# A change to a kernel

A Trainium2 kernel in raw Bass. Each change is traced through the code before it is run; then its result is given, and at the end why.

## The inputs

The reference program's inputs, by name, type and shape:

~~~text
x: float32 [8, 256, 512]
cond_2048: float32 [8, 512]
L0_cond_W_emb: float32 [512, 1024]
L0_cond_b_emb: float32 [1024]
L0_cond_g_norm: float32 [512]
L0_cond_W_qkv: float32 [512, 1536]
L0_cond_g_q: float32 [32]
L0_cond_g_k: float32 [32]
L0_cond_W_out: float32 [512, 512]
L0_ffn_norm_w: float32 [512]
L0_ffn_gate_w: float32 [32, 512]
L0_ffn_w13: float32 [32, 512, 512]
L0_ffn_w2: float32 [32, 256, 512]
L0_ffn_shared_gate_w: float32 [512, 256]
L0_ffn_shared_up_w: float32 [512, 256]
L0_ffn_shared_down_w: float32 [256, 512]
~~~

## The kernel

This version passes the check below. Parts that the changes do not touch are left out, as marked.

~~~python
from contextlib import ExitStack
import concourse.bass as bass
from concourse import mybir
F32 = mybir.dt.float32
I32 = mybir.dt.int32
U32 = mybir.dt.uint32
ALU = mybir.AluOpType
ACT = mybir.ActivationFunctionType
AX_X = mybir.AxisListType.X
P = 128
NB, SEQ, D = 8, 256, 512
KC = D // P
HEADS, DH = 16, 32
# ... lines 14 to 21 stand in the diff
CH = CAP // P
SH = NTOK // CAP
W1N, W2N = KC * 2 * I, IC * D
WN = W1N + W2N
# ... lines 26 to 43 stand in the diff
        return not first
    if off == 1:
        return not last
# ... lines 47 to 54 stand in the diff
    eng.wait_ge(sem, value)
def adaln_moe_kernel(nc, x, cond, W_emb, b_emb, g_norm, W_qkv, g_q, g_k, W_out, norm_w, gate_w, w13, w2,
                     w_gate, w_up, w_down, out):
    xn_d = nc.dram_tensor("xn_scratch", [NTOK, D], F32).ap()
    tab_d = nc.dram_tensor("slot_table", [E * CAP, 1], I32).ap()
    eo_d = nc.dram_tensor("expert_rows", [NTOK + E * CAP, D], F32).ap()
# ... lines 61 to 64 left out
    with ExitStack() as ctx:
        def sb(name, shape, dt=F32):
            return ctx.enter_context(nc.sbuf_tensor(name, shape, dt))
        def pb(name, shape):
            return ctx.enter_context(nc.psum_tensor(name, shape, F32))
        def sem(name):
            return ctx.enter_context(nc.semaphore(name))
        x_all = sb("x_all", [P, NT, D])
        wqkv = sb("wqkv", [P, KC, 3 * D])
        wout = sb("wout", [P, KC, D])
# ... lines 75 to 83 left out
        gqk = sb("gqk", [P, 3])
        nw = sb("nw", [P, D])
        gate_rows = sb("gate_rows", [E, D])
        gateT = sb("gateT", [P, KC, E])
        ident = sb("ident", [P, P])
# ... lines 89 to 92 left out
        zeros_f = sb("zeros_f", [P, 2, D])
        zeros_i = sb("zeros_i", [P, P], I32)
        xsq = sb("xsq", [P, D])
        ssx = sb("ssx", [P, 2])
        rsx = sb("rsx", [P, 2])
        xs = sb("xs", [P, 2, D])
        xmT = sb("xmT", [P, 2, KC, P])
        sq = sb("sq", [P, D])
        ss = sb("ss", [P, HEADS])
        rs = sb("rs", [P, HEADS])
        eps_x, eps_h, eps_kq = sb("eps_x", [P, 1]), sb("eps_h", [P, 1]), sb("eps_kq", [P, HEADS])
        minus_half = sb("minus_half", [P, HEADS])
# ... lines 105 to 118 stand in the diff
        xn = sb("xn", [P, 2, D])
        xnT = sb("xnT", [P, KC, P])
        lg = sb("lg", [P, NT, E])
        top8 = sb("top8", [P, NT, 8])
# ... lines 123 to 128 left out
        onehot = probs[:, :, :, :].rearrange("p a i n -> p (a i n)").rearrange("p (t k e) -> p t k e", t=NT, k=TOPK)
# ... lines 130 to 147 left out
        xrows = wqkv[:, :, 0:D]
        xTs = sb("xTs", [P, KC, P])
        sg = sb("sg", [P, I])
        hid = sb("hid", [P, I])
        hidT = sb("hidT", [P, IC, P])
        orow = sb("orow", [P, D])
# ... lines 154 to 160 stand in the diff
        psG1 = psS[:, 0, 0, :, :].rearrange("p a n -> p (a n)")
        psXT = psS[:, 0, 1, :, :].rearrange("p a (c n) -> p (a c) n", n=P)
        psG2 = psS[:, 1, 0, :, :].rearrange("p a n -> p (a n)")
        psHT = psS[:, 1, 1, 0, :].rearrange("p (c n) -> p c n", n=P)
        x_loaded = sem("x_loaded")
        emb_loaded, wemb_loaded, wqkv_loaded, wout_loaded = (sem(f"{n}_loaded") for n in ("emb", "wemb", "wqkv", "wout"))
        small_loaded, gate_loaded = sem("small_loaded"), sem("gate_loaded")
        zeros_set, ident_raw, consts_ready, table_cleared = sem("zeros_set"), sem("ident_raw"), sem("consts_ready"), sem("table_cleared")
        embT_ps, embT_sb, ss_ps, ss_added, mod_step, mod_ready = (sem(n) for n in ("embT_ps", "embT_sb", "ss_ps", "ss_added", "mod_step", "mod_ready"))
# ... lines 170 to 179 stand in the diff
        rows_in = [sem(f"rows_in{c}") for c in range(CH)]
        idx_copied, w_loaded = sem("idx_copied"), sem("w_loaded")
        xt_done, xTs_ready, g1_done, sg_ready, hid_ready, ht_done, hidT_ready, g2_done, orow_ready, orow_stored, orow_free = (
            sem(n) for n in ("xt_done", "xTs_ready", "g1_done", "sg_ready", "hid_ready", "ht_done", "hidT_ready", "g2_done", "orow_ready", "orow_stored", "orow_free"))
        slot_copied, acc_step, acc_done = sem("slot_copied"), sem("acc_step"), sem("acc_done")
        rows_c_in = [sem(f"rows_c_in{a}") for a in range(2)]
        rows_s_in = [sem(f"rows_s_in{a}") for a in range(2)]
        out_stored = sem("out_stored")
        eo_zeroed, pool_passed, xn_free = sem("eo_zeroed"), sem("pool_passed"), sem("xn_free")
        x_eps, h_eps, kq_eps = sem("x_eps"), sem("h_eps"), sem("kq_eps")
        ws_loaded, eo_complete, gqk_ready, scat_copied, slots_ready, cnt_step, w_step = (
            sem(n) for n in ("ws_loaded", "eo_complete", "gqk_ready", "scat_copied", "slots_ready", "cnt_step", "w_step"))
        block = ctx.enter_context(nc.Block())
        def batches(eng, body):
            body(0, True, False, False)
            with eng.Fori(1, NB - 2) as b:
# ... lines 196 to 205 left out
        def steps_of(eng, j, e):
            if e is None:
                return j * CH - 1, j * CH, CH
            before = eng.value_load(meta[0:1, e, 0:1], min_val=SH * CH - 1, max_val=(SH + E) * CH)
            return before, before + 1, eng.value_load(meta[0:1, e, 1:2], min_val=2, max_val=CH)
        def n_kq(b):
            return 4 * b
        @block.sync
        def _(sp):
            sp.dma_start(x_all[:, 0:TPB, :], x_t[0:TPB].rearrange("t p d -> p t d")).then_inc(x_loaded, 16)
# ... lines 216 to 218 left out
            sp.dma_start(wout[:, :, :], W_out.rearrange("(k p) n -> p k n", p=P)).then_inc(wout_loaded, 16)
            for b in range(1, NB):
                sp.wait_ge(x_loaded, 16 * b)
                sp.dma_start(x_all[:, TPB * b:TPB * (b + 1), :],
                             x_t[TPB * b:TPB * (b + 1)].rearrange("t p d -> p t d")).then_inc(x_loaded, 16)
# ... lines 224 to 254 left out
            def body(j, e, fetch):
                before, s, n = steps_of(sp, j, e)
# ... lines 257 to 287 left out
            def finish(i, more):
                for a in range(2):
                    sp.wait_ge(acc_done, 2 * i + a + 1)
                    sp.dma_start(out_t[2 * i + a], x_all[:, 2 * i + a, :]).then_inc(out_stored, 16)
# ... lines 292 to 298 left out
        def _(pool):
            def pool_wait(sem, value):
                wait(pool, sem, value)
                if not isinstance(value, int):
                    pool.sem_inc(pool_passed, 1)
            pool.memset(zeros_i[:, :], 0).then_inc(zeros_set, 1)
            pool.memset(zeros_f[:, :, :], 0.0).then_inc(zeros_set, 1)
            pool.memset(ident[:, :], 0.0).then_inc(ident_raw, 1)
# ... lines 307 to 311 left out
            pool_wait(ident_raw, 5)
            pool.affine_select(out=ident[:, :], in_=ident[:, :], compare_op=ALU.not_equal, fill=1.0, base=0,
                               pattern=[[-1, P]], channel_multiplier=1).then_inc(consts_ready, 1)
            pool.affine_select(out=tri[:, :], in_=ones[:, :], compare_op=ALU.is_ge, fill=0.0, base=-1,
                               pattern=[[1, P]], channel_multiplier=-1).then_inc(consts_ready, 1)
            pool.dma_start(bemb[:, :], b_emb.rearrange("(k p) -> p k", p=P),
# ... lines 318 to 324 stand in the diff
            pool.dma_start(gate_rows[:, :], gate_w).then_inc(gate_loaded, 16)
            pool_wait(zeros_set, 2)
            pool.dma_start(tab_d.rearrange("(p n) a -> p (n a)", p=P), zeros_i[:, :]).then_inc(table_cleared, 16)
            def rsqrt(out, squares, width, plus_eps, eps_added, done, n):
                pool_wait(done, n)
                pool.tensor_scalar(plus_eps[:, :], squares, width * EPS, None, ALU.add).then_inc(eps_added, 1)
                pool_wait(eps_added, n + 1)
                pool.tensor_tensor(out, plus_eps[:, :], minus_half[:, 0:plus_eps.shape[1]], ALU.pow).then_inc(done, 1)
            def input_rs(b, t):
                tile = TPB * b + t
                pool_wait(xsq_done, tile + 1)
                pool_wait(xs_ready, tile - 1)
                rsqrt(rsx[:, t:t + 1], ssx[:, t:t + 1], D, eps_x, x_eps, rsx_done, tile)
            def product_rs(kind, b, t):
                tile = TPB * b + t
                if kind == "op":
                    pool_wait(hsq_done, tile + 1)
                    pool_wait(xn_ready, tile - 1)
                    rsqrt(rsh[:, t:t + 1], ssh[:, t:t + 1], D, eps_h, h_eps, rsh_done, tile)
                elif kind != "v":
                    n = n_kq(b) + KQ_ORDER[kind, t]
                    pool_wait(kq_ss, n + 1)
                    pool_wait(kq_hat, n)
                    rsqrt(rs[:, :], ss[:, :], DH, eps_kq, kq_eps, kq_rs, n)
# ... lines 349 to 358 stand in the diff
                        product_rs(kind, b + off, t)
# ... lines 360 to 366 stand in the diff
                        pool_wait(xt_done, (j - 1) * CH + c + 1)
                    pool.dma_start(xrows[:, c, :], xn_t[j * CH + c]).then_inc(rows_in[c], 16)
            pool_wait(xn_stored, 16 * NT)
            shared_rows(0)
            shared_rows(1)
            pool_wait(scat_ready, 1)
            pool_wait(table_cleared, 16)
            GROUP = 4
            with pool.Fori(0, NT // GROUP) as i:
                pool.tensor_copy(scat_cur[:, :, :], scat_i[:, bass.ds(i * GROUP, GROUP), :]).then_inc(scat_copied, 1)
                pool.tensor_copy(tok_cur[:, :], tok_id[:, bass.ds(i * GROUP, GROUP)]).then_inc(scat_copied, 1)
                pool_wait(scat_copied, 2 * i + 2)
# ... lines 379 to 384 left out
                pool_wait(scattered, 16 * GROUP * TOPK * (i + 1))
# ... lines 386 to 388 left out
            def gather(e):
                pool_wait(rows_in[CH - 1], 16 * (SH + e))
                pool.tensor_copy(idx_cur[:, :], idx_all[:, bass.ds(e * CH, CH)]).then_inc(idx_copied, 1)
                pool_wait(idx_copied, e + 1)
# ... lines 393 to 396 left out
                before = pool.value_load(meta[0:1, e, 0:1], min_val=SH * CH - 1, max_val=(SH + E) * CH)
                for c in range(CH):
                    pool_wait(xt_done, (prev + c + 2) if c < 2 else before + 1)
# ... lines 400 to 402 left out
            pool_wait(idx_ready, 1)
            pool_wait(meta_ready, 1)
# ... lines 405 to 407 left out
            pool_wait(eo_complete, 1)
            def gather_slots(i, a, tile):
                if i is not None:
                    pool_wait(acc_done, 2 * i + a + 1)
                pool.tensor_copy(slot_cur[:, a, :], slot_i[:, tile, :]).then_inc(slot_copied, 1)
                pool_wait(slot_copied, tile + 1)
# ... lines 414 to 423 left out
        def _(pe):
            def transposes(dst, src, k=KC, rows=P, width=P):
                for i in range(k):
                    last = pe.transpose(dst[:, i, 0:rows], src[:, i * width:(i + 1) * width], ident[0:rows, 0:rows])
                return last
            pe.wait_ge(consts_ready, 2)
            pe.wait_ge(emb_loaded, 16)
            transposes(psP[:, 0, :, :], emb[:, :], rows=NB).then_inc(embT_ps, 1)
            pe.wait_ge(gate_loaded, 16)
            transposes(psP[:, 1, :, :], gate_rows[:, :], rows=E).then_inc(gateT_ps, 1)
            pe.wait_ge(embT_sb, 1)
            pe.wait_ge(wemb_loaded, 16)
            for j in range(2 * KC):
                for k in range(KC):
                    mm = pe.matmul(psF[:, j * NB:(j + 1) * NB], wemb[:, k, j * P:(j + 1) * P], embT[:, k, :],
# ... lines 439 to 475 stand in the diff
                    for k in range(KC):
                        mm = pe.matmul(psP[:, bank, 0, 0:E], xnT[:, k, :], gateT[:, k, :], start=(k == 0), stop=(k == KC - 1))
                    mm.then_inc(rt_ps, 1)
            def product(lhsT, rhs):
                for k in range(KC):
                    mm = pe.matmul(psF[:, :], lhsT[:, k, :], rhs[:, k, :], start=(k == 0), stop=(k == KC - 1))
                return mm
            def big(task, b, psF_free):
                kind, off, t = task
                tile = TPB * (b + off) + t
# ... lines 486 to 493 stand in the diff
                    product(xmT[:, t, :, :], wqkv[:, :, j * D:(j + 1) * D]).then_inc(v_ps if kind == "v" else kq_ps, 1)
            def psF_copied(b, u, first, last):
                while True:
                    u -= 1
# ... lines 498 to 541 stand in the diff
                        big(BIG[u], b, psF_copied(b, u, first, last))
                scores(b, 0)
                for u in range(UNITS):
                    n = UNITS * b + u
                    if u + 1 < UNITS:
# ... lines 547 to 550 left out
                    else:
                        transposed_probs(u)
                        product_of(u)
# ... lines 554 to 577 stand in the diff
                for c in range(KC):
                    mm = pe.matmul(psG1, xTs[:, c, :], w[:, c * 2 * I:(c + 1) * 2 * I], start=(c == 0), stop=(c == KC - 1))
                mm.then_inc(g1_done, 1)
# ... lines 581 to 583 left out
            def step_down(k, w):
# ... lines 585 to 588 left out
                for c in range(IC):
                    mm = pe.matmul(psG2, hidT[:, c, :], w[:, W1N + c * D:W1N + (c + 1) * D], start=(c == 0), stop=(c == IC - 1))
                mm.then_inc(g2_done, 1)
# ... lines 592 to 594 left out
            def expert(j, e, last):
                before, s, n = steps_of(pe, j, e)
# ... lines 597 to 640 left out
            pe.matmul(psO[:, :], ones[:, :], mask[:, :, :].rearrange("p t e -> p (t e)"), start=True, stop=True).then_inc(pos_ps, 1)
# ... lines 642 to 645 left out
            pe.transpose(psP[:, 0, 0, :], tab_f[:, :], ident[:, :]).then_inc(tabT_ps, 1)
# ... lines 647 to 652 left out
        def _(act):
            def input_square(b, t):
                tile = TPB * b + t
                wait(act, x_loaded, 16 * (b + 1))
                wait(act, rsx_done, tile - 1)
                wait(act, xsq_done, tile)
                act.activation(xsq[:, :], x_all[:, tile, :], ACT.Square, accum_out=ssx[:, t:t + 1]).then_inc(xsq_done, 1)
            def product_read(kind, b, t):
# ... lines 661 to 691 stand in the diff
            act.activation(embT[:, :, :], psP[:, 0, :, 0:NB], ACT.Copy).then_inc(embT_sb, 1)
            act.wait_ge(gateT_ps, 1)
# ... lines 694 to 718 stand in the diff
                        product_read(kind, b + off, t)
                exps(0)
                for u in range(UNITS):
                    if u == 0:
                        exps(u + 1)
                        product_task(u)
                        probs_read(u)
                    else:
                        probs_read(u)
                        if u + 1 < UNITS:
                            exps(u + 1)
                        product_task(u)
                    for kind, off, t, bank in SMALL[u]:
                        if exists(b, off, first, last, before_last):
                            small_read(kind, b + off, t, bank)
# ... lines 734 to 742 stand in the diff
                act.wait_ge(xt_done, k + 1)
                act.activation(xTs[:, :, :], psXT, ACT.Copy).then_inc(xTs_ready, 1)
            def step(k, more=True):
# ... lines 746 to 749 left out
            def expert(j, e, last):
                before, s, n = steps_of(act, j, e)
                step(s)
                if e is None:
                    for c in range(1, CH):
                        step(s + c, not (last and c == CH - 1))
# ... lines 756 to 776 left out
        def _(dve):
            def input_scale(b, t):
                tile = TPB * b + t
                wait(dve, rsx_done, tile + 1)
                wait(dve, xT_ps, tile - 1)
# ... lines 782 to 806 stand in the diff
                    wait(dve, xT_ps, tile + 1)
                    for k in range(KC):
# ... lines 809 to 823 stand in the diff
            dve.tensor_scalar(gnorm[:, :], gnorm[:, :], float(D) ** 0.5, None, ALU.mult).then_inc(mod_step, 1)
            dve.wait_ge(ss_added, 1)
            dve.wait_ge(mod_step, 1)
            dve.scalar_tensor_tensor(out=scale_m[:, :, :], in0=ss_emb[:, 0:KC, :].rearrange("p k b -> p b k"), scalar=1.0,
                                     in1=gnorm[:, :].unsqueeze(1).to_broadcast([P, NB, KC]),
                                     op0=ALU.add, op1=ALU.mult).then_inc(mod_ready, 1)
            dve.tensor_copy(shift_m[:, :, :], ss_emb[:, KC:2 * KC, :].rearrange("p k b -> p b k")).then_inc(mod_ready, 1)
            dve.tensor_scalar(nw[:, :], nw[:, :], float(D) ** 0.5, None, ALU.mult).then_inc(nw_ready, 1)
            dve.scalar_tensor_tensor(out=gqk[:, 2:3], in0=gqk[:, 0:1], scalar=float(DH) ** 0.5, in1=gqk[:, 1:2],
                                     op0=ALU.mult, op1=ALU.mult).then_inc(gqk_ready, 1)
            dve.wait_ge(mod_ready, 2)
            dve.wait_ge(nw_ready, 1)
# ... lines 836 to 899 stand in the diff
            def out_rows(k):
                if isinstance(k, int) and k < 0:
                    return
# ... lines 903 to 910 left out
            dve.wait_ge(lg_ready, NT)
# ... lines 912 to 928 left out
            dve.reduce_sum(mask[:, :, :], onehot[:, :, :, :].rearrange("p t k e -> p t e k"), AX_X).then_inc(mask_ready, 1)
# ... lines 930 to 933 left out
            for t in range(NT):
                dve.wait_ge(rt_step, 4 + t)
                dve.tensor_tensor(carry[:, t + 1, :], carry[:, t, :], psO[:, t * E:(t + 1) * E], ALU.add).then_inc(rt_step, 1)
            done = 4 + NT
            dve.wait_ge(rt_step, done)
            dve.tensor_tensor(pos[:, :, :], psF[:, :].rearrange("p (t e) -> p t e", e=E), carry[:, 0:NT, :], ALU.add).then_inc(rt_step, 1)
            dve.wait_ge(rt_step, done + 1)
            dve.tensor_tensor(onehot[:, :, :, :], onehot[:, :, :, :], pos[:, :, :].unsqueeze(2).to_broadcast([P, NT, TOPK, E]),
                              ALU.mult).then_inc(rt_step, 1)
# ... lines 943 to 982 left out
            def expert(j, e, last):
                before, s, n = steps_of(dve, j, e)
# ... lines 985 to 1011 left out
            with dve.Fori(0, NT // 2) as i:
                for a in range(2):
# ... lines 1014 to 1017 left out
                    for k in range(TOPK):
                        dve.wait_ge(acc_step, TOPK * tile + k + 1)
                        add = dve.scalar_tensor_tensor(out=x_all[:, tile, :], in0=rows_c[:, a, k, :], scalar=w_all[:, tile, k:k + 1],
# ... lines 1021 to 1039 left out
~~~

## The check

Each version is built for the chip and then run in the instruction-level simulator with its race detector on. The run must end, and the outputs must be finite and agree with the reference within bounds. A version can fail by a data race, a semaphore race, a deadlock, NaN or inf, wrong values, a read of memory that it has not written, or a refusal by the build. The simulator fills memory that was never written with NaN and refuses most reads of bytes that still belong to an earlier tile.

## Change 1, to the kernel above

~~~diff
--- before.py
+++ after.py
@@ -14,8 +14,10 @@
 TPB = SEQ // P
 NT = NB * TPB
 NTOK = NB * SEQ
-HPG = P // DH
-UNITS = TPB * HEADS // HPG
+HPC = P // DH
+HPU = 2
+UNITS = HEADS // HPU
+BLK = HPU * TPB
 E, I, TOPK = 32, 256, 4
 IC = I // P
 CAP = 2 * NTOK * TOPK // E
@@ -26,18 +28,18 @@
 WBUF = 3
 EPS = 1e-6
 SKIP = 1 << 20
-BIG = [("k", 1, 0), ("op", -1, 1), ("q", 1, 0), ("v", 1, 0), ("k", 1, 1), ("op", 0, 0), ("q", 1, 1), ("v", 1, 1)]
+BIG = [("op", -1, 0), ("op", -1, 1), ("k", 1, 0), ("q", 1, 0), ("k", 1, 1), ("q", 1, 1), ("v", 1, 0), ("v", 1, 1)]
 SMALL = [
-    [("oT", -1, 1, 0)],
-    [("xT", 1, 1, 0), ("qT", 0, 1, 1)],
-    [("rt", -1, 0, 1), ("nT", -1, 1, 0)],
+    [("qk", 0, 2, 0), ("xT", 1, 1, 1)],
+    [],
+    [("qk", 0, 3, 0), ("nT", -1, 0, 1)],
+    [("rt", -1, 0, 0), ("nT", -1, 1, 1)],
     [("rt", -1, 1, 0)],
-    [("oT", 0, 0, 0)],
-    [("xT", 2, 0, 0), ("qT", 1, 0, 1)],
-    [("nT", 0, 0, 0)],
-    [("kT", 1, 0, 0), ("kT", 1, 1, 1)],
+    [],
+    [("qk", 1, 0, 0)],
+    [("qk", 1, 1, 0), ("xT", 2, 0, 1)],
 ]
-XS = {0: (1, 1), 4: (2, 0)}
+XS = {0: (1, 1), 6: (2, 0)}
 KQ_ORDER = {("k", 0): 0, ("q", 0): 1, ("k", 1): 2, ("q", 1): 3}
 def exists(b, off, first, last, before_last):
     if off == -1:
@@ -47,8 +49,8 @@
     if off == 2:
         return not (last or before_last)
     return True
-def head_of(u, i):
-    return 2 * (u % KC // 2) + i // 2, 2 * (u % 2) + i % 2
+def head_of(u, a):
+    return u // 2, 2 * (u % 2) + a
 def wait(eng, sem, value):
     if isinstance(value, int) and value <= 0:
         return
@@ -105,14 +107,16 @@
         qk_hat = sb("qk_hat", [P, 4, D])
         qT = sb("qT", [P, 2, KC, P])
         kT = sb("kT", [P, KC, 2, P])
-        v_sb = sb("v_sb", [P, 2, 2 * D])
-        nmax = sb("nmax", [P, 2, HPG])
-        sums = sb("sums", [P, 2, HPG])
-        rsums = sb("rsums", [P, 2, HPG])
-        probs = sb("probs", [P, 2, HPG, SEQ])
-        probsT = sb("probsT", [P, HPG, 2, P])
-        o_sb = sb("o_sb", [P, 2, D])
-        oT = sb("oT", [P, KC, P])
+        kq_sb = sb("kq_sb", [P, D])
+        v_next = sb("v_next", [P, TPB, D])
+        v_sb = sb("v_sb", [P, TPB, D])
+        nmax = sb("nmax", [P, 2, BLK])
+        sums = sb("sums", [P, 2, BLK])
+        rsums = sb("rsums", [P, 2, BLK])
+        probs = sb("probs", [P, 2, BLK, SEQ])
+        probsT = sb("probsT", [P, HPU, TPB, SEQ])
+        oT = sb("oT", [P, TPB, KC, P])
+        h_sb = sb("h_sb", [P, D])
         hsq = sb("hsq", [P, D])
         ssh = sb("ssh", [P, 2])
         rsh = sb("rsh", [P, 2])
@@ -154,7 +158,7 @@
         rows_c = wbuf[:, :, :].rearrange("p a n -> p (a n)")[:, 0:2 * 4 * D].rearrange("p (a k n) -> p a k n", a=2, k=4)
         rows_s = xrows[:, 0:2, :]
         slot_cur = sb("slot_cur", [P, 2, TOPK], I32)
-        psS = pb("psS", [P, 2, 2, 2, SEQ])
+        psS = pb("psS", [P, 2, HPU, TPB, SEQ])
         psP = pb("psP", [P, 2, KC, P])
         psO = pb("psO", [P, D])
         psF = pb("psF", [P, D])
@@ -170,10 +174,10 @@
         gateT_ps, gateT_sb, wout_ready, gqk_step, nw_ready = (sem(n) for n in ("gateT_ps", "gateT_sb", "wout_ready", "gqk_step", "nw_ready"))
         xsq_done, rsx_done, xs_ready, xT_ps, xT_sb = (sem(n) for n in ("xsq_done", "rsx_done", "xs_ready", "xT_ps", "xT_sb"))
         kq_ps, kq_sq, kq_ss, kq_rs, kq_hat, v_ps, v_ready = (sem(n) for n in ("kq_ps", "kq_sq", "kq_ss", "kq_rs", "kq_hat", "v_ps", "v_ready"))
-        qT_ps, qT_ready, kT_ps, kT_ready = (sem(n) for n in ("qT_ps", "qT_ready", "kT_ps", "kT_ready"))
+        kq_copied, h_copied, v_moved, qk_ps, qk_ready = (sem(n) for n in ("kq_copied", "h_copied", "v_moved", "qk_ps", "qk_ready"))
         scores_ready, max_ready, exp_done, sums_read = (sem(n) for n in ("scores_ready", "max_ready", "exp_done", "sums_read"))
-        pT_ps, pT_sb0, pT_sb1, pv_done, o_ready = (sem(n) for n in ("pT_ps", "pT_sb0", "pT_sb1", "pv_done", "o_ready"))
-        oT_ps, oT_ready, h_ps, hsq_done, rsh_done, xn_ready, h_added = (sem(n) for n in ("oT_ps", "oT_ready", "h_ps", "hsq_done", "rsh_done", "xn_ready", "h_added"))
+        pT_ps, pT_sb0, pT_sb1, pv_done, probs_ready = (sem(n) for n in ("pT_ps", "pT_sb0", "pT_sb1", "pv_done", "probs_ready"))
+        oT_ready, h_ps, hsq_done, rsh_done, xn_ready, h_added = (sem(n) for n in ("oT_ready", "h_ps", "hsq_done", "rsh_done", "xn_ready", "h_added"))
         nT_ps, nT_ready, rt_ps, lg_ready, xn_stored = (sem(n) for n in ("nT_ps", "nT_ready", "rt_ps", "lg_ready", "xn_stored"))
         top_done, rt_step, wexp_in, wexp_done, mask_ready, pos_ps, w_ready = (sem(n) for n in ("top_done", "rt_step", "wexp_in", "wexp_done", "mask_ready", "pos_ps", "w_ready"))
         scat_ready, meta_ready, scattered, tab_loaded, tabf_ready, tabT_ps, idx_ready = (sem(n) for n in ("scat_ready", "meta_ready", "scattered", "tab_loaded", "tabf_ready", "tabT_ps", "idx_ready"))
@@ -318,7 +322,7 @@
                            allow_slow_non_contiguous=True).then_inc(small_loaded, 16)
             pool.dma_start(gnorm[:, :], g_norm.rearrange("(k p) -> p k", p=P),
                            allow_slow_non_contiguous=True).then_inc(small_loaded, 16)
-            for i in range(HPG):
+            for i in range(HPC):
                 pool.dma_start(gqk[i * DH:(i + 1) * DH, 0:1], g_q.rearrange("(p a) -> p a", a=1)).then_inc(small_loaded, 16)
                 pool.dma_start(gqk[i * DH:(i + 1) * DH, 1:2], g_k.rearrange("(p a) -> p a", a=1)).then_inc(small_loaded, 16)
             pool.dma_start(nw[:, :], norm_w.rearrange("(a d) -> a d", a=1).to_broadcast([P, D])).then_inc(small_loaded, 16)
@@ -349,10 +353,12 @@
             input_rs(0, 0)
             input_rs(0, 1)
             input_rs(1, 0)
-            for t in range(TPB):
-                for kind in "kqv":
-                    product_rs(kind, 0, t)
+            for kind, _, t in BIG[2:]:
+                product_rs(kind, 0, t)
             def body(b, first, last, before_last):
+                pool_wait(v_ready, TPB * (b + 1))
+                pool_wait(pv_done, UNITS * b)
+                pool.tensor_copy(v_sb[:, :, :], v_next[:, :, :]).then_inc(v_moved, 1)
                 for u in range(UNITS):
                     kind, off, t = BIG[u]
                     if exists(b, off, first, last, before_last):
@@ -360,7 +366,8 @@
                     if u in XS and exists(b, XS[u][0], first, last, before_last):
                         input_rs(b + XS[u][0], XS[u][1])
             batches(pool, body)
-            product_rs("op", NB - 1, 1)
+            for t in range(TPB):
+                product_rs("op", NB - 1, t)
             def shared_rows(j):
                 for c in range(CH):
                     if not (isinstance(j, int) and j == 0):
@@ -439,37 +446,33 @@
                                    start=(k == 0), stop=(k == KC - 1))
             mm.then_inc(ss_ps, 1)
             def scores(b, u):
-                t, n = u // KC, UNITS * b + u
-                wait(pe, qT_ready, TPB * b + t + 1)
-                wait(pe, kT_ready, TPB * (b + 1))
+                n = UNITS * b + u
+                wait(pe, qk_ready, KC * b + u // 2 + 1)
                 wait(pe, exp_done, n - 1)
-                for i in range(HPG):
-                    g, row = head_of(u, i)
+                for a in range(HPU):
+                    g, row = head_of(u, a)
                     rows = slice(row * DH, (row + 1) * DH)
-                    mm = pe.matmul(psS[:, u % 2, i % 2, i // 2, :], qT[rows, t, g, :],
-                                   kT[rows, g, :, :].rearrange("p t n -> p (t n)"), start=True, stop=True)
+                    for t in range(TPB):
+                        mm = pe.matmul(psS[:, u % 2, a, t, :], qT[rows, t, g, :],
+                                       kT[rows, g, :, :].rearrange("p t n -> p (t n)"), start=True, stop=True)
                 mm.then_inc(scores_ready, 1)
             def small(task, b, u, in_loop=True):
                 kind, off, t, bank = task
                 tile = TPB * (b + off) + t
                 n = UNITS * b + u
-                if in_loop and bank is not None:
+                if in_loop:
                     wait(pe, pT_sb0 if bank == 0 else pT_sb1, n + 1)
                 if kind == "xT":
                     wait(pe, xs_ready, tile + 1)
                     transposes(psP[:, bank, :, :], xs[:, t, :]).then_inc(xT_ps, 1)
-                if kind == "oT":
-                    wait(pe, o_ready, KC * (tile + 1))
-                    transposes(psP[:, bank, :, :], o_sb[:, t, :]).then_inc(oT_ps, 1)
                 if kind == "nT":
                     wait(pe, xn_ready, tile + 1)
                     transposes(psP[:, bank, :, :], xn[:, t, :]).then_inc(nT_ps, 1)
-                if kind == "qT":
-                    wait(pe, kq_hat, n_kq(b + off) + KQ_ORDER["q", t] + 1)
-                    transposes(psP[:, bank, :, :], qk_hat[:, KQ_ORDER["q", t], :]).then_inc(qT_ps, 1)
-                if kind == "kT":
-                    wait(pe, kq_hat, n_kq(b + off) + KQ_ORDER["k", t] + 1)
-                    transposes(psP[:, bank, :, :], qk_hat[:, KQ_ORDER["k", t], :]).then_inc(kT_ps, 1)
+                if kind == "qk":
+                    wait(pe, kq_hat, n_kq(b + off) + 4)
+                    for i, m in enumerate((KQ_ORDER["q", 0], KQ_ORDER["q", 1], KQ_ORDER["k", 0], KQ_ORDER["k", 1])):
+                        tr = pe.transpose(psP[:, bank, i, :], qk_hat[:, m, t * P:(t + 1) * P], ident[:, :])
+                    tr.then_inc(qk_ps, 1)
                 if kind == "rt":
                     wait(pe, nT_ready, tile + 1)
                     wait(pe, lg_ready, tile)
@@ -486,8 +489,8 @@
                 for s, v in psF_free:
                     wait(pe, s, v)
                 if kind == "op":
-                    wait(pe, oT_ready, tile + 1)
-                    product(oT, wout).then_inc(h_ps, 1)
+                    wait(pe, oT_ready, KC * (b + off + 1))
+                    product(oT[:, t, :, :], wout).then_inc(h_ps, 1)
                 else:
                     wait(pe, xT_sb, tile + 1)
                     j = "qkv".index(kind)
@@ -498,44 +501,43 @@
                     if u < 0:
                         return [(v_ready, TPB * (b + 1))]
                     kind, off, t = BIG[u]
-                    if not exists(b, off, first, last, False):
-                        continue
-                    if kind == "op":
-                        return [(h_added, TPB * (b + off) + t + 1)]
-                    if kind == "v":
-                        return [(v_ready, TPB * (b + off) + t + 1)]
-                    return [(kq_hat, n_kq(b + off) + KQ_ORDER[kind, t] + 1)]
+                    if exists(b, off, first, last, False):
+                        return [copy_of(kind, b + off, t)]
+            def copy_of(kind, b, t):
+                if kind == "op":
+                    return h_copied, TPB * b + t + 1
+                if kind == "v":
+                    return v_ready, TPB * b + t + 1
+                return kq_copied, n_kq(b) + KQ_ORDER[kind, t] + 1
             pe.wait_ge(ss_added, 1)
             pe.wait_ge(gateT_sb, 1)
             for t in range(TPB):
                 small(("xT", 0, t, t), 0, 0, in_loop=False)
             pe.wait_ge(wqkv_loaded, 16)
             before = []
-            for t in range(TPB):
-                for kind in "kqv":
-                    big((kind, 0, t), 0, before)
-                    before = [(v_ready, t + 1)] if kind == "v" else [(kq_hat, KQ_ORDER[kind, t] + 1)]
-                if t == 0:
-                    pe.wait_ge(xT_sb, 2)
-                    small(("xT", 1, 0, 0), 0, 0, in_loop=False)
-                    small(("qT", 0, 0, 1), 0, 0, in_loop=False)
-            pe.wait_ge(xT_sb, 3)
-            pe.wait_ge(qT_ready, 1)
-            small(("kT", 0, 0, 0), 0, 0, in_loop=False)
-            small(("kT", 0, 1, 1), 0, 0, in_loop=False)
+            for kind, _, t in BIG[2:]:
+                big((kind, 0, t), 0, before)
+                before = [copy_of(kind, 0, t)]
+            small(("xT", 1, 0, 1), 0, 0, in_loop=False)
+            small(("qk", 0, 0, 0), 0, 0, in_loop=False)
+            pe.wait_ge(qk_ready, 1)
+            small(("qk", 0, 1, 0), 0, 0, in_loop=False)
             pe.wait_ge(wout_ready, 1)
             def body(b, first, last, before_last):
                 def transposed_probs(u):
                     n = UNITS * b + u
-                    wait(pe, exp_done, n + 1)
+                    wait(pe, probs_ready, n + 1)
                     if u:
-                        for kind, off, t, bank in SMALL[u - 1]:
-                            if bank is not None and exists(b, off, first, last, before_last):
-                                done = {"oT": oT_ready, "xT": xT_sb, "nT": nT_ready, "qT": qT_ready, "kT": kT_ready, "rt": lg_ready}[kind]
-                                wait(pe, done, TPB * (b + off) + t + 1)
-                    for i in range(HPG):
-                        for c in range(TPB):
-                            tr = pe.transpose(psP[:, i // 2, (i % 2) * 2 + c, :], probs[:, u % 2, i, c * P:(c + 1) * P], ident[:, :])
+                        held = [(k, b + off, t) for k, off, t, _ in SMALL[u - 1] if exists(b, off, first, last, before_last)]
+                    else:
+                        held = [("qk", b, 1)] + ([] if last else [("xT", b + 1, 0)])
+                    for kind, bb, t in held:
+                        done = {"xT": xT_sb, "nT": nT_ready, "qk": qk_ready, "rt": lg_ready}[kind]
+                        wait(pe, done, (KC if kind == "qk" else TPB) * bb + t + 1)
+                    for a in range(HPU):
+                        for t in range(TPB):
+                            for c in range(TPB):
+                                tr = pe.transpose(psP[:, a, c * TPB + t, :], probs[:, u % 2, a * TPB + t, c * P:(c + 1) * P], ident[:, :])
                     tr.then_inc(pT_ps, 1)
                 def product_of(u):
                     if exists(b, BIG[u][1], first, last, before_last):
@@ -554,24 +556,23 @@
                     for task in SMALL[u]:
                         if exists(b, task[1], first, last, before_last):
                             small(task, b, u)
-                    wait(pe, o_ready, n)
                     wait(pe, pT_sb0, n + 1)
                     wait(pe, pT_sb1, n + 1)
-                    wait(pe, v_ready, TPB * (b + 1))
-                    for i in range(HPG):
-                        g, row = head_of(u, i)
-                        h = g * HPG + row
-                        at = i * DH
+                    wait(pe, v_moved, b + 1)
+                    wait(pe, oT_ready, KC * b + u // 2)
+                    for a in range(HPU):
+                        g, row = head_of(u, a)
+                        h = g * HPC + row
                         for c in range(TPB):
-                            mm = pe.matmul(psO[:, at:at + DH], probsT[:, i, c, :],
-                                           v_sb[:, b % 2, c * D + h * DH:c * D + (h + 1) * DH],
-                                           start=(c == 0), stop=(c == TPB - 1))
+                            mm = pe.matmul(psO[row * DH:(row + 1) * DH, 0:SEQ], v_sb[:, c, h * DH:(h + 1) * DH],
+                                           probsT[:, a, c, :], start=(c == 0), stop=(c == TPB - 1))
                     mm.then_inc(pv_done, 1)
             batches(pe, body)
-            small(("oT", -1, 1, 0), NB, 0, in_loop=False)
-            big(("op", -1, 1), NB, [(h_added, NT - 1)])
-            small(("rt", -1, 0, 1), NB, 0, in_loop=False)
-            small(("nT", -1, 1, 0), NB, 0, in_loop=False)
+            big(("op", -1, 0), NB, [(h_copied, NT - TPB)])
+            big(("op", -1, 1), NB, [(h_copied, NT - 1)])
+            small(("nT", -1, 0, 1), NB, 0, in_loop=False)
+            small(("rt", -1, 0, 0), NB, 0, in_loop=False)
+            small(("nT", -1, 1, 1), NB, 0, in_loop=False)
             small(("rt", -1, 1, 0), NB, 0, in_loop=False)
             def step_gate_up(k, w):
                 wait(pe, xTs_ready, k + 1)
@@ -661,31 +662,33 @@
                 tile = TPB * b + t
                 if kind == "v":
                     wait(act, v_ps, tile + 1)
-                    act.activation(v_sb[:, b % 2, t * D:(t + 1) * D], psF[:, :], ACT.Copy).then_inc(v_ready, 1)
+                    wait(act, v_moved, b)
+                    act.activation(v_next[:, t, :], psF[:, :], ACT.Copy).then_inc(v_ready, 1)
                 elif kind == "op":
                     wait(act, h_ps, tile + 1)
+                    wait(act, xn_ready, tile)
+                    act.activation(h_sb[:, :], psF[:, :], ACT.Copy).then_inc(h_copied, 1)
+                    wait(act, h_copied, tile + 1)
                     wait(act, rsh_done, tile - 1)
                     wait(act, hsq_done, tile)
-                    act.activation(hsq[:, :], psF[:, :], ACT.Square, accum_out=ssh[:, t:t + 1]).then_inc(hsq_done, 1)
+                    act.activation(hsq[:, :], h_sb[:, :], ACT.Square, accum_out=ssh[:, t:t + 1]).then_inc(hsq_done, 1)
                 else:
                     n = n_kq(b) + KQ_ORDER[kind, t]
                     wait(act, kq_ps, n + 1)
+                    wait(act, kq_hat, n)
+                    act.activation(kq_sb[:, :], psF[:, :], ACT.Copy).then_inc(kq_copied, 1)
+                    wait(act, kq_copied, n + 1)
                     wait(act, kq_ss, n)
-                    act.activation(sq[:, :], psF[:, :], ACT.Square).then_inc(kq_sq, 1)
+                    act.activation(sq[:, :], kq_sb[:, :], ACT.Square).then_inc(kq_sq, 1)
             def small_read(kind, b, t, bank):
                 tile = TPB * b + t
-                if kind == "oT":
-                    wait(act, oT_ps, tile + 1)
-                    act.activation(oT[:, :, :], psP[:, bank, :, :], ACT.Copy).then_inc(oT_ready, 1)
                 if kind == "nT":
                     wait(act, nT_ps, tile + 1)
                     act.activation(xnT[:, :, :], psP[:, bank, :, :], ACT.Copy).then_inc(nT_ready, 1)
-                if kind == "qT":
-                    wait(act, qT_ps, tile + 1)
-                    act.activation(qT[:, t, :, :], psP[:, bank, :, :], ACT.Copy, scale=gqk[:, 2:3]).then_inc(qT_ready, 1)
-                if kind == "kT" and t == 1:
-                    wait(act, kT_ps, tile + 1)
-                    act.activation(kT[:, :, t, :], psP[:, bank, :, :], ACT.Copy).then_inc(kT_ready, 1)
+                if kind == "qk":
+                    wait(act, qk_ps, KC * b + t + 1)
+                    act.activation(qT[:, :, t, :], psP[:, bank, 0:TPB, :], ACT.Copy, scale=gqk[:, 2:3])
+                    act.activation(kT[:, t, :, :], psP[:, bank, TPB:2 * TPB, :], ACT.Copy).then_inc(qk_ready, 1)
             input_square(0, 0)
             input_square(0, 1)
             act.wait_ge(embT_ps, 1)
@@ -694,25 +697,24 @@
             act.activation(gateT[:, :, :], psP[:, 1, :, 0:E], ACT.Copy).then_inc(gateT_sb, 1)
             input_square(1, 0)
             act.wait_ge(gqk_ready, 1)
-            for t in range(TPB):
-                for kind in "kqv":
-                    product_read(kind, 0, t)
-                if t == 0:
-                    small_read("qT", 0, 0, 1)
-            small_read("kT", 0, 1, 1)
+            for kind, _, t in BIG[2:]:
+                product_read(kind, 0, t)
+            small_read("qk", 0, 0, 0)
+            small_read("qk", 0, 1, 0)
             def body(b, first, last, before_last):
                 def exps(u):
                     n = UNITS * b + u
                     wait(act, max_ready, n + 1)
                     wait(act, pT_ps, n - 1)
                     wait(act, sums_read, n - 1)
-                    for i in range(HPG):
-                        ex = act.activation(probs[:, u % 2, i, :], psS[:, u % 2, i % 2, i // 2, :], ACT.Exp,
+                    for i in range(BLK):
+                        ex = act.activation(probs[:, u % 2, i, :], psS[:, u % 2, i // TPB, i % TPB, :], ACT.Exp,
                                             bias=nmax[:, u % 2, i:i + 1], accum_out=sums[:, u % 2, i:i + 1])
                     ex.then_inc(exp_done, 1)
                 def probs_read(u):
                     wait(act, pT_ps, UNITS * b + u + 1)
-                    act.activation(probsT[:, 2:4, :, :].rearrange("p i c n -> p (i c) n"), psP[:, 1, :, :], ACT.Copy).then_inc(pT_sb1, 1)
+                    act.activation(probsT[:, 1, :, :].rearrange("p c n -> p (c n)"),
+                                   psP[:, 1, :, :].rearrange("p c n -> p (c n)"), ACT.Copy).then_inc(pT_sb1, 1)
                 def product_task(u):
                     kind, off, t = BIG[u]
                     if exists(b, off, first, last, before_last):
@@ -734,9 +736,10 @@
                     if u in XS and exists(b, XS[u][0], first, last, before_last):
                         input_square(b + XS[u][0], XS[u][1])
             batches(act, body)
-            small_read("oT", NB - 1, 1, 0)
-            product_read("op", NB - 1, 1)
-            small_read("nT", NB - 1, 1, 0)
+            for t in range(TPB):
+                product_read("op", NB - 1, t)
+            for t in range(TPB):
+                small_read("nT", NB - 1, t, 1)
             act.wait_ge(wexp_in, 1)
             act.activation(wexp[:, :, :], wexp[:, :, :], ACT.Exp).then_inc(wexp_done, 1)
             def rows_turned(k):
@@ -782,25 +785,25 @@
                 dve.tensor_scalar(xs[:, t, :], x_all[:, tile, :], rsx[:, t:t + 1], None, ALU.mult).then_inc(xs_ready, 1)
             def product_read(kind, b, t):
                 tile = TPB * b + t
-                if kind == "v":
-                    return
                 if kind == "op":
+                    wait(dve, h_copied, tile + 1)
+                    dve.tensor_tensor(x_all[:, tile, :], h_sb[:, :], x_all[:, tile, :], ALU.add).then_inc(h_added, 1)
                     wait(dve, rsh_done, tile + 1)
                     wait(dve, xn_free, tile - 1)
                     wait(dve, nT_ps, tile - 1)
-                    dve.scalar_tensor_tensor(out=xn[:, t, :], in0=psF[:, :], scalar=rsh[:, t:t + 1], in1=nw[:, :],
+                    dve.scalar_tensor_tensor(out=xn[:, t, :], in0=h_sb[:, :], scalar=rsh[:, t:t + 1], in1=nw[:, :],
                                              op0=ALU.mult, op1=ALU.mult).then_inc(xn_ready, 1)
-                    dve.tensor_tensor(x_all[:, tile, :], psF[:, :], x_all[:, tile, :], ALU.add).then_inc(h_added, 1)
-                    return
-                m = KQ_ORDER[kind, t]
-                n = n_kq(b) + m
-                wait(dve, kq_sq, n + 1)
-                wait(dve, kq_rs, n)
-                dve.reduce_sum(ss[:, :], sq[:, :].rearrange("p (h d) -> p h d", d=DH), AX_X).then_inc(kq_ss, 1)
-                wait(dve, kq_rs, n + 1)
-                wait(dve, qT_ps if kind == "q" else kT_ps, TPB * (b - 1) + t + 1)
-                dve.tensor_tensor(qk_hat[:, m, :].rearrange("p (h d) -> p h d", d=DH), psF[:, :].rearrange("p (h d) -> p h d", d=DH),
-                                  rs[:, :].unsqueeze(2).to_broadcast([P, HEADS, DH]), ALU.mult).then_inc(kq_hat, 1)
+                elif kind != "v":
+                    m = KQ_ORDER[kind, t]
+                    n = n_kq(b) + m
+                    wait(dve, kq_sq, n + 1)
+                    wait(dve, kq_rs, n)
+                    dve.reduce_sum(ss[:, :], sq[:, :].rearrange("p (h d) -> p h d", d=DH), AX_X).then_inc(kq_ss, 1)
+                    wait(dve, kq_rs, n + 1)
+                    wait(dve, qk_ps, KC * b)
+                    dve.tensor_tensor(qk_hat[:, m, :].rearrange("p (h d) -> p h d", d=DH),
+                                      kq_sb[:, :].rearrange("p (h d) -> p h d", d=DH),
+                                      rs[:, :].unsqueeze(2).to_broadcast([P, HEADS, DH]), ALU.mult).then_inc(kq_hat, 1)
             def small_read(kind, b, t, bank):
                 tile = TPB * b + t
                 if kind == "xT":
@@ -809,15 +812,12 @@
                         ts = dve.tensor_scalar(xmT[:, t, k, :], psP[:, bank, k, :], scale_m[:, b, k:k + 1],
                                                shift_m[:, b, k:k + 1], ALU.mult, ALU.add)
                     ts.then_inc(xT_sb, 1)
-                if kind == "kT" and t == 0:
-                    wait(dve, kT_ps, tile + 1)
-                    dve.tensor_copy(kT[:, :, t, :], psP[:, bank, :, :]).then_inc(kT_ready, 1)
                 if kind == "rt":
                     wait(dve, rt_ps, tile + 1)
                     dve.tensor_copy(lg[:, tile, :], psP[:, bank, 0, 0:E]).then_inc(lg_ready, 1)
             input_scale(0, 0)
             input_scale(0, 1)
-            dve.wait_ge(small_loaded, 16 * (3 + 2 * HPG))
+            dve.wait_ge(small_loaded, 16 * (3 + 2 * HPC))
             dve.wait_ge(ss_ps, 1)
             dve.tensor_tensor(ss_emb[:, :, :], psF[:, 0:2 * KC * NB].rearrange("p (j b) -> p j b", b=NB),
                               bemb[:, :].unsqueeze(2).to_broadcast([P, 2 * KC, NB]), ALU.add).then_inc(ss_added, 1)
@@ -836,64 +836,66 @@
             small_read("xT", 0, 0, 0)
             small_read("xT", 0, 1, 1)
             input_scale(1, 0)
-            for t in range(TPB):
-                for kind in "kqv":
-                    product_read(kind, 0, t)
-                if t == 0:
-                    small_read("xT", 1, 0, 0)
+            for kind, _, t in BIG[2:]:
+                product_read(kind, 0, t)
+            small_read("xT", 1, 0, 1)
             dve.wait_ge(wout_loaded, 16)
             dve.wait_ge(consts_ready, 2)
             for k in range(KC):
                 tt = dve.tensor_tensor(wout[:, k, k * P:(k + 1) * P], wout[:, k, k * P:(k + 1) * P], ident[:, :], ALU.add)
             tt.then_inc(wout_ready, 1)
-            small_read("kT", 0, 0, 0)
             def body(b, first, last, before_last):
                 def row_max(u):
                     n = UNITS * b + u
                     wait(dve, scores_ready, n + 1)
                     wait(dve, exp_done, n - 1)
-                    dve.tensor_reduce(nmax[:, u % 2, :].rearrange("p (g r) -> p g r", g=2),
-                                      psS[:, u % 2, :, :, :].rearrange("p r g n -> p g r n"), AX_X, ALU.max,
-                                      negate=True).then_inc(max_ready, 1)
+                    dve.tensor_reduce(nmax[:, u % 2, :].rearrange("p (a t) -> p a t", a=HPU), psS[:, u % 2, :, :, :],
+                                      AX_X, ALU.max, negate=True).then_inc(max_ready, 1)
+                def normalise(u):
+                    n = UNITS * b + u
+                    wait(dve, exp_done, n + 1)
+                    wait(dve, probs_ready, n - 1)
+                    dve.reciprocal(rsums[:, u % 2, :], sums[:, u % 2, :]).then_inc(sums_read, 1)
+                    wait(dve, sums_read, n + 1)
+                    for i in range(BLK):
+                        ts = dve.tensor_scalar(probs[:, u % 2, i, :], probs[:, u % 2, i, :], rsums[:, u % 2, i:i + 1], None, ALU.mult)
+                    ts.then_inc(probs_ready, 1)
                 def probs_read(u):
                     wait(dve, pT_ps, UNITS * b + u + 1)
-                    dve.tensor_copy(probsT[:, 0:2, :, :].rearrange("p i c n -> p (i c) n"), psP[:, 0, :, :]).then_inc(pT_sb0, 1)
+                    dve.tensor_copy(probsT[:, 0, :, :].rearrange("p c n -> p (c n)"),
+                                    psP[:, 0, :, :].rearrange("p c n -> p (c n)")).then_inc(pT_sb0, 1)
                 def product_task(u):
+                    if u < 0:
+                        return
                     kind, off, t = BIG[u]
                     if exists(b, off, first, last, before_last):
                         product_read(kind, b + off, t)
                 row_max(0)
+                normalise(0)
                 for u in range(UNITS):
                     n = UNITS * b + u
+                    if u:
+                        probs_read(u)
                     if u + 1 < UNITS:
                         row_max(u + 1)
-                    if u == 0:
-                        product_task(u)
+                    product_task(u - 1)
+                    if u + 1 < UNITS:
+                        normalise(u + 1)
+                    if not u:
                         probs_read(u)
-                    else:
-                        probs_read(u)
-                        product_task(u)
                     for kind, off, t, bank in SMALL[u]:
                         if exists(b, off, first, last, before_last):
                             small_read(kind, b + off, t, bank)
-                    t = u // KC
-                    tile = TPB * b + t
-                    wait(dve, exp_done, n + 1)
-                    dve.reciprocal(rsums[:, u % 2, :], sums[:, u % 2, :]).then_inc(sums_read, 1)
-                    wait(dve, sums_read, n + 1)
-                    wait(dve, pv_done, n + 1)
-                    wait(dve, oT_ps, tile - 1)
-                    g0, row0 = head_of(u, 0)
-                    heads = o_sb[:, t, :].rearrange("p (g r d) -> p g r d", g=KC, d=DH)[:, g0:g0 + 2, row0:row0 + 2, :]
-                    dve.tensor_tensor(heads, psO[:, 0:HPG * DH].rearrange("p (g r d) -> p g r d", g=2, d=DH),
-                                      rsums[:, u % 2, :].rearrange("p (g r) -> p g r", g=2).unsqueeze(3).to_broadcast([P, 2, 2, DH]),
-                                      ALU.mult).then_inc(o_ready, 1)
+                    if u % 2:
+                        wait(dve, pv_done, n + 1)
+                        dve.tensor_copy(oT[:, :, u // 2, :], psO[:, 0:SEQ].rearrange("p (t n) -> p t n", n=P)).then_inc(oT_ready, 1)
                     if u in XS and exists(b, XS[u][0], first, last, before_last):
                         input_scale(b + XS[u][0], XS[u][1])
             batches(dve, body)
-            product_read("op", NB - 1, 1)
-            small_read("rt", NB - 1, 0, 1)
-            small_read("rt", NB - 1, 1, 0)
+            for t in range(TPB):
+                product_read("op", NB - 1, t)
+            for t in range(TPB):
+                small_read("rt", NB - 1, t, 0)
             def hidden(k):
                 wait(dve, sg_ready, k + 1)
                 dve.tensor_tensor(hid[:, :], psG1[:, I:2 * I], sg[:, :], ALU.mult).then_inc(hid_ready, 1)
~~~

### Trace

**Step 1. The hunks in order.**
- Constants: HPG becomes HPC=4, HPU=2, UNITS=16/2=8, BLK=4.
- BIG, SMALL and XS are rewritten, and head_of is changed.
- Buffers: kq_sb, v_next, h_sb and a two-tile oT are added; v_sb and probsT are reshaped; o_sb goes.
- psS keeps 4 banks, with axes (parity, a, t).
- Semaphores kq_copied, h_copied, v_moved, qk_ps, qk_ready and probs_ready come in; qT_*, kT_*, o_ready and oT_ps go.
- Pool: the prologue follows BIG[2:], each batch gets a v_next to v_sb copy, and there are two final op tiles.
- PE: scores, small, big, psF release, prologue, transposed_probs, product with V into psO, and epilogue.
- ACT: PSUM copies to kq_sb and h_sb, and qk reads.
- DVE: op and kq read from SBUF, normalise is new, product_task(u - 1) is delayed, and psO is copied to oT on odd units.

**Step 2. PSUM layout.** psS is 2·2·2·256·4 = 8 KiB, 4 banks; psP takes 2, psO 1 and psF 1, so 8 in all. Do the scores put two row tiles in one bank? The row is 2*(u%2)+a and the bank is (u%2, a), so each bank sees one row group only. Reuse waits on `exp_done, n - 1`. For u=2 that is exp_done ≥ 1, which means unit 0 has been read.

**Step 3. Product with V.** v_sb[:, c, h*32:...] is K=128, M=32, and probsT[:, a, c, :] has N=256. The output lies at partitions row*32 of psO, columns 0:256. u=0 writes rows 0 and 1, u=1 writes rows 2 and 3, and DVE copies all of it at u=1. u=2 waits `oT_ready, KC*b + 1`, which orders that copy before the overwrite. For the op products, PE issues product_of(1) before the pv of unit 1. The Trainium skill's TensorE page says matmuls start and complete in program order, so pv_done also covers the old reads of oT.

**Step 4. V hand-over.** Is v_sb overwritten while still in use? Pool waits v_ready 2(b+1) and pv_done 8b, then increments v_moved. PE waits v_moved b+1. ACT writes batch b+1's v_next after v_moved b+1. At b=0, v_ready=2 comes from the prologue and pv_done 0 is skipped. The three waits form no cycle.

**Step 5. q and k.** The BIG order is k0,q0,k1,q1, matching KQ_ORDER 0..3. The qk tasks of batch 0 are g=0,1 in the prologue, g=2 at SMALL[0] and g=3 at SMALL[2]; scores(4) needs qk_ready 4b+3 and scores(6) needs 4b+4. The next batch's qk_hat writes wait qk_ps 4(b+1), reached at u=2. DVE runs BIG[2] in trip u=3, after that. kq_sb is rewritten only after `kq_hat, n`.

**Step 6. Input tiles, first trip.** Which instruction makes xs for tile 3, that is (b+1, 1) at b=0? The DVE prologue has input_scale(0,0), (0,1) and (1,0), so xs_ready reaches 3. The fourth increment can come only from XS[0]=(1,1), in the body. SMALL[0] now holds ("xT", 1, 1, 1), while it previously stood in SMALL[1], one unit after XS[0].

**Step 7. The PE side at b=0, u=0.** exists(0, 1, ...) is true, since this is not the last batch. small runs `wait(pe, xs_ready, tile + 1)` with tile = 2·1+1 = 3, so it needs xs_ready ≥ 4 before it transposes and increments xT_ps to 4. Earlier xT transposes are tiles 0, 1 and 2, leaving xT_ps at 3.

**Step 8. The DVE side at b=0, u=0.** The order is row_max(0), normalise(0), row_max(1), product_task(-1) which returns, normalise(1), probs_read(0), and then the loop over SMALL[0]. The qk entry does nothing on DVE. The xT entry runs `wait(dve, xT_ps, tile + 1)`, which is xT_ps ≥ 4. Only after that loop does DVE reach `if u in XS ...: input_scale(...)`, whose tensor_scalar carries `.then_inc(xs_ready, 1)`.

**Step 9. Can another line break this?** DVE waits for xT_ps=4 from PE. PE waits for xs_ready=4, which comes later on the same DVE queue. ACT's input_square(1, 1) and Pool's input_rs produce rsx only; neither increments xs_ready. The shown xs_ready increment is in input_scale alone, and VectorE's queue is strict FIFO by the skill's TensorE page, so the later scale cannot pass the wait. The cycle is closed in the first batch. The other entry, ("xT", 2, 0, 1) at SMALL[7], has its scale at XS[6], one unit ahead, and is sound.

**Step 10. Remaining places.**
- normalise waits exp_done n+1 and increments probs_ready, and PE waits probs_ready n+1. sums is released by sums_read.
- probsT is rewritten only after the next pT_ps, which PE issues after the earlier pv.
- h_sb is rewritten after xn_ready, whose instruction follows the x_all add on DVE.
- The held list at u=0 covers qk(b,1) and xT(b+1,0).
- In the epilogue, bank 1 goes from nT to nT with rt's nT_ready wait between them.
- Lines 547-550 on PE are left out. They cannot supply the missing xs_ready, because only DVE does.

**Step 11. Weighing.** The layout, V and qk hand-overs hold on the printed lines. The first fault met is the circular wait in unit 0 of batch 0: DVE waits for the transpose of a tile that it scales later in the same trip. It occurs on every schedule, before any output is produced. The forecast is a deadlock.

Verdict before the run: it deadlocks (chance of passing: 2 in 100).

### Result

The version deadlocked.

~~~text
DeadlockException: Deadlock detected!
simulate(): machine quiescent with 18 timeline(s) still parked — deadlock:
  Core 0: DVE waits for PE, PE waits for DVE.
  The program has branches, so an instruction said to be still to come may never run.
  Core 0: DVE is stuck at I-3973 (TensorScalarPtr, kernel.py:812): xT_ps (Sem125) is 3 and must be >= 4. PE I-1277 (Matmult, kernel.py:434) would add 1, but comes 3 instructions aft
~~~

## Trying a fix

Steps 6 to 9 found this fault. The DVE line stopped at xT_ps 3, needing 4, is step 8's wait; PE I-1277 is step 7's transpose. The message is cut after that. The repair can put tile 3's transpose one unit behind `XS[0]`; `SMALL[1]` is empty.

~~~diff
--- before.py
+++ after.py
@@ -31,6 +31,6 @@
 BIG = [("op", -1, 0), ("op", -1, 1), ("k", 1, 0), ("q", 1, 0), ("k", 1, 1), ("q", 1, 1), ("v", 1, 0), ("v", 1, 1)]
 SMALL = [
-    [("qk", 0, 2, 0), ("xT", 1, 1, 1)],
-    [],
+    [("qk", 0, 2, 0)],
+    [("xT", 1, 1, 1)],
     [("qk", 0, 3, 0), ("nT", -1, 0, 1)],
     [("rt", -1, 0, 0), ("nT", -1, 1, 1)],
~~~

DVE now scales tile (b+1, 1) at the end of trip 0, before either engine reaches its transpose in trip 1. PE waits for `pT_sb1` before using bank 1, and `transposed_probs(2)` picks up the `xT_sb` wait from `SMALL[1]`. The first consumer, `BIG[4]`, comes later. No buffer or count changes. A second fault hidden by the early deadlock, or one in left-out lines, is the remaining risk. Chance of passing: 77 in 100.

The patched version stopped with an error in the simulator.

~~~text
ValueError: sem-ge-reg wait on semaphore #151 (rsh_done) compares with register Activation_tmp_3246 = -1, which the hardware reads as unsigned 4294967295. A wait value must be between 0 and 2147483647.
~~~

### A second try, on top of the first

The first fault is gone; another that it hid now shows. In the first `Fori` trip, b = 1, the new `("op", -1, 0)` gives tile = 2·(1 − 1) + 0 = 0. ACT's `wait(act, rsh_done, tile - 1)` therefore compares with -1. `wait` skips only Python integers, not registers. The old `("op", -1, 1)` began at tile 1, value 0. Pool's `xn_ready` and DVE's `xn_free` and `nT_ps` waits repeat the slip. On ACT, `xn_ready` at tile already implies `rsh_done` at tile; on Pool, `hsq_done` at tile + 1 implies `xn_ready` at tile. Both can name tile. The DVE waits instead move behind the xn write, naming tile: the count that the next write needs, without asking SP's left-out code for more.

~~~diff
--- before.py
+++ after.py
@@ -344,5 +344,5 @@
                 if kind == "op":
                     pool_wait(hsq_done, tile + 1)
-                    pool_wait(xn_ready, tile - 1)
+                    pool_wait(xn_ready, tile)
                     rsqrt(rsh[:, t:t + 1], ssh[:, t:t + 1], D, eps_h, h_eps, rsh_done, tile)
                 elif kind != "v":
@@ -670,5 +670,5 @@
                     act.activation(h_sb[:, :], psF[:, :], ACT.Copy).then_inc(h_copied, 1)
                     wait(act, h_copied, tile + 1)
-                    wait(act, rsh_done, tile - 1)
+                    wait(act, rsh_done, tile)
                     wait(act, hsq_done, tile)
                     act.activation(hsq[:, :], h_sb[:, :], ACT.Square, accum_out=ssh[:, t:t + 1]).then_inc(hsq_done, 1)
@@ -790,8 +790,8 @@
                     dve.tensor_tensor(x_all[:, tile, :], h_sb[:, :], x_all[:, tile, :], ALU.add).then_inc(h_added, 1)
                     wait(dve, rsh_done, tile + 1)
-                    wait(dve, xn_free, tile - 1)
-                    wait(dve, nT_ps, tile - 1)
                     dve.scalar_tensor_tensor(out=xn[:, t, :], in0=h_sb[:, :], scalar=rsh[:, t:t + 1], in1=nw[:, :],
                                              op0=ALU.mult, op1=ALU.mult).then_inc(xn_ready, 1)
+                    wait(dve, xn_free, tile)
+                    wait(dve, nT_ps, tile)
                 elif kind != "v":
                     m = KQ_ORDER[kind, t]
~~~

All four waits now start at 0. Before xn is written for tile T, DVE has already waited for T − 1 on `xn_free` and `nT_ps`, as before. For tile (b-1, 1) the transpose of `SMALL[2]` is needed during DVE's trip 2; its `pT_sb0` count is already given, so no cycle appears. SP's left-out stores could hold a similar negative count or another order, and a later fault may still be hidden. Chance of passing: 73 in 100.

The patched version passed the check.

The run confirms the two patches together; the patched version was not run on a chip, and no run tested a hunk of the second patch alone. Both faults are cured, but the moved DVE waits order more than needed: DVE now stops for `xn_free` and `nT_ps` before later work that does not need them. SP's count is the same but asked for earlier. That SP can give it by then rests on left-out lines, and only the run that passed supports it. In the forecasts, "before either engine reaches its transpose" is false: PE may already stand at its wait. "its `pT_sb0` count" belongs to the `qk` task; the `nT` task itself waits for `pT_sb1`.

## Why change 1 failed

The deciding rule for the deadlock is the code's own waits plus the statement, in the Trainium skill's TensorE page, that VectorE's queue is strict FIFO: on one such queue, a wait for a result may not stand ahead of the instruction that makes its input. Before the change the task stood one unit after `XS[0]`, in `SMALL[1]`, which protected it. A chip would hang as well (not run).

The second fault follows another rule. A count held in a register is compared as unsigned, as the simulator's message states, so a wait that means "nothing yet" in Python must not become negative in a `Fori` trip. Before the change, the product of tile 0 was `("op", 0, 0)` in the first batch, where b is a Python integer and `wait` returns at once. The loop's own first product came one tile later.

The trace in hindsight. The forecast of a deadlock was right, and steps 6 to 9 decided it. Two closures rest on PE lines that are left out: step 3's "PE issues product_of(1) before the pv of unit 1" and step 10's "which PE issues after the earlier pv". The printed `else` branch shows that order, but the `if` it belongs to is left out. The deadlock came in batch 0 and hid the negative count, which needs the first `Fori` trip. The trace did not evaluate the op waits at b = 1. Step 9's "produce rsx only" is false of ACT: `input_square` writes `xsq` and `ssx`, and only Pool writes `rsx`. Neither increments `xs_ready`, so the cycle stands. The patched version passed, so its layout, V and q/k hand-overs drew no complaint from the check in the later batches either.

To carry over. When a task table is reshuffled in a software pipeline, compare each entry's unit with the unit that produces its input, and check on every in-order queue that the producer precedes any wait for a result made from that input. Then evaluate every wait count at the first trip of the register loop: a guard that skips Python integers does not protect a register from going negative.
